# A change to a kernel

A Trainium2 kernel in raw Bass. Each change is traced through the code before it is run; then its result is given, and at the end why.

## The inputs

From the reference program:

~~~python
kernel_name = 'mk_adj_resnorm_d4_adj_r2_8dc669'
~~~

The reference program's inputs, by name, type and shape:

~~~text
x: float32 [32, 256, 256]
adj: float32 [32, 256, 256]
nodemask: bool [32, 256]
L0_gnn_W: float32 [256, 512]
L1_gnn_W1: float32 [256, 256]
L1_gnn_b1: float32 [256]
L1_gnn_W2: float32 [256, 256]
L1_gnn_b2: float32 [256]
L1_gnn_W3: float32 [256, 256]
L1_gnn_b3: float32 [256]
L2_gnn_W_qkv: float32 [256, 1536]
L2_gnn_W_out: float32 [512, 256]
L2_gnn_b_out: float32 [256]
L3_gnn_W_qk: float32 [128, 256]
L3_gnn_W_v: float32 [256, 256]
~~~

## The kernel

This version passes the check below. Parts that the changes do not touch are left out, as marked.

~~~python
from contextlib import ExitStack
import numpy as np
import concourse.bass as bass
from concourse import mybir
F32 = mybir.dt.float32
F32R = mybir.dt.float32r
ALU = mybir.AluOpType
ACT = mybir.ActivationFunctionType
AX = mybir.AxisListType
def graph_blocks_kernel(nc, x_d, adj_d, nodemask, xT_d, adjT_d, w0_d, w123_d, L1_b1, L1_b2, L1_b3, wqkv_d, wout_d,
                        L2_bout, w3_d, out):
    G, N, F = out.shape
# ... lines 13 to 29 left out
    with ctx:
# ... lines 31 to 34 left out
        def sems(name, n=2):
            return [sem(f"{name}_{i}") for i in range(n)]
# ... lines 37 to 73 left out
        x1_pre = sb("x1_pre", [P, NT, F])
        x1 = sb("x1", [P, NT, F])
# ... lines 76 to 78 left out
        x2_pre = sb("x2_pre", [P, NT, F])
        x2 = sb("x2", [P, NT, F])
# ... lines 81 to 92 left out
        x3_pre = sb("x3_pre", [P, NT, F])
        x3 = sb("x3", [P, NT, F])
# ... lines 95 to 106 left out
        x4_pre = sb("x4_pre", [P, NT, F])
        y_sb = sb("y_sb", [P, 2, NT, F])
        wout_raw = y_sb.rearrange("p b t f -> p (b t) f")
# ... lines 110 to 114 left out
        def hid_of(g):
            return x3_pre if g == 1 else hid
# ... lines 117 to 119 left out
        mv = sb("mv", [P, 4, NT, 2])
# ... lines 121 to 148 left out
            return ap.rearrange("p (a b) -> p a b", a=2)
        dma_w0, dma_w123 = sems("dma_w0"), sems("dma_w123", 3)
        (dma_mask, dma_w3, dma_wqkv, dma_wout, dma_biases) = (
            sem(n) for n in ("dma_mask", "dma_w3", "dma_wqkv", "dma_wout", "dma_biases"))
        dma_x, dma_adj, dma_mask_row, dma_out = (sems(n) for n in ("dma_x", "dma_adj", "dma_mask_row", "dma_out"))
        dma_xT, dma_adjT = sems("dma_xT"), sems("dma_adjT")
        pool_const, pool_ident = sem("pool_const"), sem("pool_ident")
        pool_var, pool_rstd = sems("pool_var", 4), sems("pool_rstd", 4)
        pool_minus, pool_centre = sems("pool_minus"), sems("pool_centre")
        act_x3, act_y = sem("act_x3"), sem("act_y")
        (pe_mask, pe_w0, pe_w3, pe_xT, pe_adjT, pe_sup0, pe_self, pe_agg, pe_gcn, pe_x2T, pe_v,
         pe_qk, pe_scores, pe_probT, pe_pv, pe_y, pe_x3T, pe_proj3, pe_adjk, pe_gate_row, pe_gate_col) = (
            sem(n) for n in ("pe_mask", "pe_w0", "pe_w3", "pe_xT", "pe_adjT", "pe_sup0", "pe_self", "pe_agg",
                             "pe_gcn", "pe_x2T", "pe_v", "pe_qk", "pe_scores", "pe_probT", "pe_pv",
                             "pe_y", "pe_x3T", "pe_proj3", "pe_adjk", "pe_gate_row", "pe_gate_col"))
        pe_sup, pe_hid = sems("pe_sup", 3), sems("pe_hid")
        (act_w, act_mask, act_mask_fp, act_xT, act_adjT, act_deg, act_exp_adj, act_minus_big, act_sup0, act_self,
         act_x1_hi, act_x2T, act_v, act_qk, act_exp, act_probT, act_oT, act_x3T, act_qkv3, act_gate_exp,
         act_gate_col) = (
            sem(n) for n in ("act_w", "act_mask", "act_mask_fp", "act_xT", "act_adjT", "act_deg", "act_exp_adj",
                             "act_minus_big", "act_sup0", "act_self", "act_x1_hi", "act_x2T", "act_v", "act_qk",
                             "act_exp", "act_probT", "act_oT", "act_x3T", "act_qkv3", "act_gate_exp",
                             "act_gate_col"))
        act_sup, act_hid, act_hid_hi = sems("act_sup", 3), sems("act_hid"), sems("act_hid_hi")
# ... lines 173 to 185 stand in the diff
        def nth(g, p):
            return min(PAIRS * g + p + 1, PAIRS * G)
        def nth2(g, p, i):
            return min(2 * (PAIRS * g + p) + i + 1, 2 * PAIRS * G)
        def live(g):
# ... lines 191 to 202 stand in the diff
            def fetch(dst, src, g, semaphore):
                sp.dma_start(dst[:, g % 2], src[bass.ds(g, 1)].rearrange("g p n f -> (g p) n f")) \
                    .then_inc(semaphore[g % 2], 16)
            def load_x(g):
                fetch(xT_sb, xT_d, g, dma_xT)
            def load_adjT(g):
                fetch(adjT_sb, adjT_d, g, dma_adjT)
            def load_adj(g):
                fetch(adj_sb, adj_d, g, dma_adj)
            def load_nodes(g):
                fetch(x_sb, x_d, g, dma_x)
                sp.dma_start(mask_row[:, g % 2], nodemask[bass.ds(g, 1)].broadcast_to([P, N])) \
                    .then_inc(dma_mask_row[g % 2], 16)
            def load_rest(g):
                load_adjT(g)
                load_adj(g)
                load_nodes(g)
            def load(g):
                reuse(sp, dve_x1_pre, once(g - 2))
                reuse(sp, dve_adjT, once(g - 2))
                reuse(sp, dve_xT, once(g - 2))
                reuse(sp, dve_adj_sum, once(g - 2))
                reuse(sp, act_deg, once(g - 2))
                reuse(sp, dve_extra, once(g - 2))
                reuse(sp, act_minus_big, once(g - 2))
                load_x(g)
# ... lines 229 to 235 stand in the diff
            load_x(0)
            def load_w0(half):
                sp.dma_start(w0_raw[:, :, (1 - half) * F:(2 - half) * F], w0_d[half]).then_inc(dma_w0[half], 16)
            def load_w123(i):
                sp.dma_start(w123_raw[:, i], w123_d[i]).then_inc(dma_w123[i], 16)
            load_w0(0)
            load_w0(1)
            load_adjT(0)
            load_x(1)
            load_adj(0)
            load_w123(0)
            load_nodes(0)
            load_adjT(1)
            load_w123(1)
            load_w123(2)
            sp.dma_start(b1_col[:, :], L1_b1.rearrange("(k p) -> p k", p=P), allow_slow_non_contiguous=True) \
                .then_inc(dma_biases, 16)
            sp.dma_start(b2_col[:, :], L1_b2.rearrange("(k p) -> p k", p=P), allow_slow_non_contiguous=True) \
                .then_inc(dma_biases, 16)
            sp.dma_start(b3_row[:, :], L1_b3.rearrange("(a f) -> a f", a=1).broadcast_to([P, F])) \
                .then_inc(dma_biases, 16)
            sp.dma_start(bout_row[:, :], L2_bout.rearrange("(a f) -> a f", a=1).broadcast_to([P, F])) \
                .then_inc(dma_biases, 16)
            load_adj(1)
            load_nodes(1)
            sp.dma_start(wqkv_raw[:, :, :], wqkv_d).then_inc(dma_wqkv, 16)
            sp.dma_start(wout_raw[:, :, :], wout_d).then_inc(dma_wout, 16)
            sp.dma_start(w3_raw[:, :, :], w3_d).then_inc(dma_w3, 16)
            for k in range(2, G + 6):
                if live(k):
                    load(k)
                if live(k - 6):
                    store(k - 6)
            for b in range(2):
                sp.wait_ge(dma_out[b], 16 * (G // 2))
        @block.gpsimd
        def _(pool):
            nc.gpsimd.memset(one[:, :], 1.0)
            nc.gpsimd.memset(eps[:, :], LN_EPS)
            nc.gpsimd.memset(minus_half[:, :], -0.5).then_inc(pool_const, 1)
            nc.gpsimd.memset(ident[:, :], 0.0).then_inc(pool_ident, 1)
            pool.wait_ge(pool_ident, 1)
            nc.gpsimd.affine_select(out=ident[:, :], in_=ident[:, :], compare_op=ALU.not_equal, fill=1.0,
                                    base=0, pattern=[[-1, P]], channel_multiplier=1).then_inc(pool_ident, 1)
            pool.wait_ge(pool_const, 1)
            def norm_rstd(k, g):
                if not live(g):
                    return
                pool.wait_ge(dve_mv[k], once(g))
                nc.gpsimd.tensor_tensor(mv[:, k, :, 1], mv[:, k, :, 1], eps[:, :], ALU.add) \
                    .then_inc(pool_var[k], 1)
# ... lines 287 to 293 stand in the diff
                    pool.wait_ge(pool_rstd[k], once(g))
                    nc.gpsimd.tensor_tensor(centre[:, k - 2], minus_mean[:, k - 2], rstd[:, k], ALU.mult) \
                        .then_inc(pool_centre[k - 2], 1)
            def slot(s):
                norm_rstd(3, s - 4)
                norm_rstd(1, s)
                norm_rstd(2, s - 2)
                norm_rstd(0, s + 1)
            def first_graphs():
                norm_rstd(0, 0)
                norm_rstd(0, 1)
                norm_rstd(1, 0)
                norm_rstd(0, 2)
                norm_rstd(1, 1)
                norm_rstd(1, 2)
                norm_rstd(2, 0)
                norm_rstd(0, 3)
                norm_rstd(2, 1)
                norm_rstd(1, 3)
                norm_rstd(0, 4)
                norm_rstd(3, 0)
                norm_rstd(1, 4)
                norm_rstd(2, 2)
                norm_rstd(0, 5)
# ... lines 318 to 327 left out
        def _(act):
            def copy(dst, src, scale=1.0):
                return nc.scalar.activation(dst, src, ACT.Copy, scale=scale)
            def weight_hi(dst, src):
                return copy(dst, src).then_inc(act_w, 1)
# ... lines 333 to 366 left out
            def degrees(g):
# ... lines 368 to 370 left out
                reuse(act, dve_rdeg, once(g - 1))
# ... lines 372 to 375 left out
            def adj_exp(g):
# ... lines 377 to 379 left out
                reuse(act, dve_extra, once(g - 1))
# ... lines 381 to 392 left out
            def sup0_hi(g):
# ... lines 394 to 399 left out
                else:
                    reuse(act, pe_gcn, once(g - 1))
                    act.wait_ge(pe_sup0, once(g))
                copy(sup_of(g)[0][:, :, :], halves(bank(SUP0))).then_inc(act_sup0, 1)
            def self_copy(g):
# ... lines 405 to 407 left out
                reuse(act, dve_agg, once(g - 1))
                copy(self_part[:, :, :], halves(bank(SELF))).then_inc(act_self, 1)
            def x1_hi(g):
                if not live(g):
                    return
                act.wait_ge(dve_x[0], once(g))
                copy(fT_of(g)[0][:, :, :], x1[:, :, :]).then_inc(act_x1_hi, 1)
# ... lines 415 to 466 left out
                if not live(g):
                    return
                act.wait_ge(pe_pv, nth(g, p))
                copy(oT[0][:, p], bank(PV[p])[:, 0:N]).then_inc(act_oT, 1)
            def x3_hi(g):
                if not live(g):
                    return
                act.wait_ge(pe_x3T, once(g))
                copy(x3T[0][:, :, :], halves(bank(X3T))).then_inc(act_x3T, 1)
            def tail_qkv(g):
                if not live(g):
                    return
                act.wait_ge(pe_proj3, once(g))
                copy(qkv3[:, :, :], bank2(PROJ3)[:, :, 0:L3C]).then_inc(act_qkv3, 1)
            def gate_exps(g):
                if not live(g):
                    return
                act.wait_ge(dve_gate_shift, once(g))
                nc.scalar.activation(gate_exp[:, :], bank(GATE_ROW)[0:1, 0:N], ACT.Exp, bias=gate_shift[:, :],
                                     scale=-1.0, accum_out=gate_sum[:, :]).then_inc(act_gate_exp, 1)
            def gate_column(g):
                if not live(g):
                    return
# ... lines 490 to 496 stand in the diff
                    reuse(act, dve_x4_pre, once(g - 1))
                if k == 3:
                    reuse(act, dma_out[g % 2], 16 * (g // 2))
                src, dst = ((x3_pre, x3), (x4_pre, y_sb[:, g % 2]))[k - 2]
                for t in range(NT):
                    last = nc.scalar.activation(dst[:, t], src[:, t], ACT.Identity,
                                                bias=centre[:, k - 2, t:t + 1], scale=rstd[:, k, t:t + 1])
                last.then_inc(act_y if k == 3 else act_x3, 1)
            def slot(s):
                probs_t(s - 3, 2, 0)
                probs_t(s - 3, 2, 1)
                hidden(0, s - 1)
                hidden_hi(0, s - 1)
                probs_t(s - 3, 3, 0)
                probs_t(s - 3, 3, 1)
                out_hi(s - 3, 2)
                x_hi(s)
                degrees(s)
                exps(s - 2, 0, 0)
                out_hi(s - 3, 3)
                gate_exps(s - 4)
                sup_hi(1, s - 1)
                exps(s - 2, 0, 1)
                qk_hi(s - 2, 2)
                exps(s - 2, 1, 0)
                hidden(1, s - 1)
                hidden_hi(1, s - 1)
                adj_exp(s)
                exps(s - 2, 1, 1)
                mask_bias(s - 1)
                adj_hi(s)
                norm_apply(3, s - 5)
                sup_hi(2, s - 1)
                sup0_hi(s)
                values(s - 2)
                self_copy(s)
                qk_hi(s - 2, 3)
                gate_column(s - 4)
                probs_t(s - 2, 0, 0)
                probs_t(s - 2, 0, 1)
                probs_t(s - 2, 1, 0)
                probs_t(s - 2, 1, 1)
                x2_hi(s - 1)
                norm_apply(2, s - 3)
# ... lines 541 to 548 stand in the diff
                sup_hi(0, s)
                tail_qkv(s - 3)
                out_hi(s - 2, 1)
                qk_hi(s - 1, 1)
            def first_graphs():
                x_hi(0)
                w0_hi(0)
                w0_hi(1)
                adj_hi(0)
                sup0_hi(0)
                x_hi(1)
                degrees(0)
                self_copy(0)
                mask_bias(0)
                adj_exp(0)
                adj_hi(1)
                w123_hi(0)
                w123_hi(1)
                sup0_hi(1)
                self_copy(1)
                x1_hi(0)
                degrees(1)
                w123_hi(2)
                adj_exp(1)
# ... lines 573 to 656 left out
                norm_apply(2, 0)
                x3_hi(0)
# ... lines 659 to 673 left out
                x_hi(4)
                hidden_hi(0, 3)
                out_hi(1, 2)
                out_hi(1, 3)
                adj_hi(4)
                gate_exps(0)
                sup_hi(1, 3)
                exps(2, 0, 0)
                exps(2, 0, 1)
                exps(2, 1, 0)
                exps(2, 1, 1)
                qk_hi(2, 2)
                hidden(1, 3)
                hidden_hi(1, 3)
                self_copy(4)
                adj_exp(4)
                sup_hi(2, 3)
                mask_bias(3)
                sup0_hi(4)
                values(2)
                qk_hi(2, 3)
                gate_column(0)
                probs_t(2, 0, 0)
                probs_t(2, 0, 1)
# ... lines 698 to 706 stand in the diff
                out_hi(2, 1)
                exps(2, 3, 0)
                qk_hi(3, 0)
                exps(2, 3, 1)
                sup_hi(0, 4)
                tail_qkv(1)
                qk_hi(3, 1)
            def last_graphs():
                probs_t(G - 2, 2, 0)
                probs_t(G - 2, 2, 1)
                probs_t(G - 2, 3, 0)
                probs_t(G - 2, 3, 1)
                qk_hi(G - 1, 2)
                norm_apply(3, G - 4)
                exps(G - 1, 0, 0)
                out_hi(G - 2, 2)
                exps(G - 1, 0, 1)
                out_hi(G - 2, 3)
                exps(G - 1, 1, 0)
                exps(G - 1, 1, 1)
                gate_exps(G - 3)
                qk_hi(G - 1, 3)
                probs_t(G - 1, 0, 0)
                gate_column(G - 3)
                probs_t(G - 1, 0, 1)
                probs_t(G - 1, 1, 0)
# ... lines 733 to 745 stand in the diff
                probs_t(G - 1, 2, 1)
                probs_t(G - 1, 3, 0)
                probs_t(G - 1, 3, 1)
                out_hi(G - 1, 2)
# ... lines 750 to 762 stand in the diff
                slot(s)
            last_graphs()
        @block.vector
        def _(dve):
            V_ = nc.vector
            def f32(ap):
                return ap.bitcast(F32)
            def lo(dst, src, hi_part):
                return V_.tensor_tensor(dst, src, f32(hi_part), ALU.subtract)
            def weight_lo(dst, src, hi_part, number, last=True):
                dve.wait_ge(act_w, number)
                step = lo(dst, src, hi_part)
                if last:
                    step.then_inc(dve_w, 1)
            def wqkv_lo(k):
                for i in range(3):
                    weight_lo(wqkv[1][:, k, i].rearrange("p (h d) -> p h d", d=D),
                              wqkv_raw[:, k].rearrange("p (h i d) -> p i h d", i=3, d=D)[:, i],
                              wqkv[0][:, k, i].rearrange("p (h d) -> p h d", d=D), W_QKV + k, last=i == 2)
            def w0_lo(half):
                cols = slice((1 - half) * F, (2 - half) * F)
                weight_lo(w0[1][:, :, cols], w0_raw[:, :, cols], w0[0][:, :, cols], W0 + half)
            def w123_lo(i):
                weight_lo(w123[1][:, i], w123_raw[:, i], w123[0][:, i], W1 + i)
# ... lines 787 to 790 left out
            def norm_sums(k, src):
                for t in range(NT):
                    last = V_.bn_stats(out=bn[:, k, t], in_=src[:, t])
                last.then_inc(dve_bn[k], 1)
            def norm_stats(k, g):
                if not live(g):
                    return
                if k == 0:
                    dve.wait_ge(dve_x1_pre, once(g))
                if k == 1:
                    dve.wait_ge(dve_x2_pre, once(g))
                if k == 2:
                    dve.wait_ge(dve_x3_pre, once(g))
                if k == 3:
                    dve.wait_ge(dve_x4_pre, once(g))
                norm_sums(k, (x1_pre, x2_pre, x3_pre, x4_pre)[k])
            def norm_mean(k, g):
                if not live(g):
                    return
                dve.wait_ge(dve_bn[k], once(g))
                for t in range(NT):
                    last = V_.bn_aggr(out=mv[:, k, t], in_=bn[:, k, t])
                last.then_inc(dve_mv[k], 1)
            def norm_apply(k, g):
# ... lines 815 to 825 stand in the diff
                dve.wait_ge(act_xT, once(g))
                lo(fT_of(g)[1][:, :, :], xT_sb[:, g % 2], fT_of(g)[0][:, :, :]).then_inc(dve_xT, 1)
            def adj_lo(g):
                if not live(g):
                    return
                dve.wait_ge(act_adjT, once(g))
                lo(adjT[1][:, g % ADJS], adjT_sb[:, g % 2], adjT[0][:, g % ADJS]).then_inc(dve_adjT, 1)
            def degrees(g):
                if not live(g):
                    return
                dve.wait_ge(act_deg, once(g))
                V_.tensor_scalar(rdeg[:, :], deg[:, :], DEG_EPS, None, ALU.max).then_inc(dve_deg, 1)
                dve.wait_ge(dve_deg, once(g))
                V_.reciprocal(rdeg[:, :], rdeg[:, :]).then_inc(dve_rdeg, 1)
            def adj_sum(g):
                if not live(g):
                    return
                dve.wait_ge(act_exp_adj, once(g))
                V_.tensor_tensor(exp_adj[:, :, :], exp_adj[:, :, :], adj_sb[:, g % 2], ALU.add) \
                    .then_inc(dve_adj_sum, 1)
            def adj_extra(g):
                if not live(g):
                    return
# ... lines 849 to 851 left out
                reuse(dve, dve_prob, nth2(g - 2, 3, 1))
# ... lines 853 to 863 left out
            def aggregate(g):
# ... lines 865 to 869 left out
                for t in range(NT):
                    last = V_.scalar_tensor_tensor(out=x1_pre[:, t], in0=bank(AGG)[:, t * F:(t + 1) * F],
# ... lines 872 to 874 left out
            def relu_residual(g):
# ... lines 876 to 879 left out
                V_.scalar_tensor_tensor(out=x1_pre[:, :, :], in0=x1_pre[:, :, :], scalar=0.0, in1=x_sb[:, g % 2],
                                        op0=ALU.max, op1=ALU.add).then_inc(dve_x1_pre, 1)
            def bias_sum(dst, src, row):
                return V_.tensor_tensor(dst, src, row[:, :].unsqueeze(1).broadcast_to([P, NT, F]), ALU.add)
            def x1_bias(g):
# ... lines 885 to 888 left out
                bias_sum(x1_b3[:, :, :], x1[:, :, :], b3_row).then_inc(dve_x1_b3, 1)
            def x2_bias(g):
                if not live(g):
                    return
                bias_sum(x2_bout[:, g % 2], x2[:, :, :], bout_row).then_inc(dve_x2_bout, 1)
            def x1_lo(g):
# ... lines 895 to 897 left out
                lo(fT_of(g)[1][:, :, :], x1[:, :, :], fT_of(g)[0][:, :, :]).then_inc(dve_x1_lo, 1)
            def sup_lo(layer, g):
# ... lines 900 to 902 left out
                lo(sup_of(g)[1][:, :, :], halves(bank(SUP[layer])), sup_of(g)[0][:, :, :]).then_inc(dve_sup[layer], 1)
            def hidden_lo(layer, g):
# ... lines 905 to 907 left out
                lo(hidT_of(g)[1][:, :, :], hid_of(g)[:, :, :], hidT_of(g)[0][:, :, :]).then_inc(dve_hid[layer], 1)
            def gcn_out(g):
# ... lines 910 to 912 left out
                V_.tensor_tensor(x2_pre[:, :, :], halves(bank(GCN)), x1_b3[:, :, :], ALU.add) \
                    .then_inc(dve_x2_pre, 1)
            def x2_lo(g):
                if not live(g):
                    return
                dve.wait_ge(act_x2T, once(g))
                lo(x2T[1][:, :, :], halves(bank(X2T)), x2T[0][:, :, :]).then_inc(dve_x2T, 1)
# ... lines 920 to 934 left out
                last.then_inc(dve_scores, 1)
            def recip_sums(g, p):
                if not live(g):
                    return
                dve.wait_ge(act_exp, nth2(g, p, 1))
                dve.wait_ge(act_exp, nth2(g, p, 0))
                V_.reciprocal(rsum[:, p % 2], psum_exp[:, p % 2]).then_inc(dve_rsum, 1)
            def probs(g, p, h):
                if not live(g):
                    return
                if h == 0:
                    dve.wait_ge(dve_rsum, nth(g, p))
                for i in range(NT):
                    last = V_.scalar_tensor_tensor(out=prob[:, p % 2, i, h], in0=prob[:, p % 2, i, h],
                                                   scalar=rsum[:, p % 2, h, i:i + 1], in1=extra[:, g % 2, i],
                                                   op0=ALU.mult, op1=ALU.add)
                last.then_inc(dve_prob, 1)
            def out_lo(g, p):
                if not live(g):
                    return
                dve.wait_ge(act_oT, nth(g, p))
                lo(oT[1][:, p], bank(PV[p])[:, 0:N], oT[0][:, p]).then_inc(dve_oT, 1)
            def attention_out(g):
# ... lines 958 to 964 stand in the diff
            def x3_lo(g):
                if not live(g):
                    return
                dve.wait_ge(act_x3T, once(g))
                lo(x3T[1][:, :, :], halves(bank(X3T)), x3T[0][:, :, :]).then_inc(dve_x3T, 1)
            def tail_k(g):
                if not live(g):
                    return
                dve.wait_ge(act_qkv3, once(g))
                V_.tensor_copy(k3[:, :, 0], qkv3[:, :, D:2 * D]).then_inc(dve_k3_hi, 1)
                dve.wait_ge(dve_k3_hi, once(g))
                lo(k3[:, :, 1], qkv3[:, :, D:2 * D], k3[:, :, 0]).then_inc(dve_k3, 1)
            def tail_gate(g):
                if not live(g):
                    return
                dve.wait_ge(pe_adjk, once(g))
                for t in range(NT):
                    last = V_.tensor_tensor_reduce(
                        out=gate_junk[:, t], in0=bank(ADJK)[:, t * P:(t + 1) * P].rearrange("p (a d) -> p a d", a=2),
                        in1=qkv3[:, t, 0:D].unsqueeze(1).broadcast_to([P, 2, D]), scale=-QK_SCALE, scalar=0.0,
                        op0=ALU.mult, op1=ALU.add, accum_out=minus_gate[:, t:t + 1])
                last.then_inc(dve_gate, 1)
            def gate_maximum(g):
                if not live(g):
                    return
                dve.wait_ge(pe_gate_row, once(g))
                V_.tensor_reduce(gate_shift[:, :], bank(GATE_ROW)[0:1, 0:N], AX.X, ALU.min).then_inc(dve_gate_shift, 1)
            def gate_probs(g):
                if not live(g):
                    return
                dve.wait_ge(act_gate_exp, once(g))
                V_.reciprocal(gate_rsum[:, :], gate_sum[:, :]).then_inc(dve_gate_rsum, 1)
                dve.wait_ge(dve_gate_rsum, once(g))
                V_.tensor_scalar(gate_prob[:, :], gate_exp[:, :], gate_rsum[:, :], None, ALU.mult) \
                    .then_inc(dve_gate_prob, 1)
            def tail_out(g):
# ... lines 1001 to 1008 stand in the diff
                                                   op0=ALU.mult, op1=ALU.add)
                last.then_inc(dve_x4_pre, 1)
            def slot(s):
                scores(s - 4, 0, 0)
                hidden_lo(0, s - 3)
                scores(s - 4, 0, 1)
                out_lo(s - 5, 2)
                gate_maximum(s - 6)
                x1_bias(s - 3)
                out_lo(s - 5, 3)
                gate_probs(s - 6)
                scores(s - 4, 1, 0)
                sup_lo(1, s - 3)
                x_lo(s - 2)
                scores(s - 4, 1, 1)
                recip_sums(s - 4, 0)
                qk_lo(s - 4, 2)
                probs(s - 4, 0, 0)
                probs(s - 4, 0, 1)
                degrees(s - 2)
                hidden_lo(1, s - 3)
                adj_sum(s - 2)
                recip_sums(s - 4, 1)
                probs(s - 4, 1, 0)
                attention_out(s - 5)
                adj_lo(s - 2)
                sup_lo(2, s - 3)
                norm_stats(2, s - 5)
                probs(s - 4, 1, 1)
                gcn_out(s - 3)
                sup0_lo(s - 2)
                norm_mean(2, s - 5)
                norm_stats(1, s - 3)
                norm_mean(1, s - 3)
                aggregate(s - 2)
                relu_residual(s - 2)
                norm_apply(1, s - 3)
                qk_lo(s - 4, 3)
                tail_out(s - 6)
                norm_stats(0, s - 2)
# ... lines 1049 to 1056 stand in the diff
                x3_lo(s - 5)
                out_lo(s - 4, 0)
                recip_sums(s - 4, 2)
                x1_lo(s - 2)
                probs(s - 4, 2, 0)
                qk_lo(s - 3, 0)
                probs(s - 4, 2, 1)
                recip_sums(s - 4, 3)
                tail_k(s - 5)
                sup_lo(0, s - 2)
                out_lo(s - 4, 1)
                norm_mean(3, s - 6)
                probs(s - 4, 3, 0)
                probs(s - 4, 3, 1)
                x2_bias(s - 3)
                qk_lo(s - 3, 1)
                tail_gate(s - 5)
                adj_extra(s - 2)
            def first_graphs():
                x_lo(0)
                w0_lo(0)
                w0_lo(1)
                adj_lo(0)
                sup0_lo(0)
# ... lines 1081 to 1088 left out
                norm_apply(0, 0)
# ... lines 1090 to 1105 left out
                norm_apply(0, 1)
# ... lines 1107 to 1115 left out
                norm_apply(1, 0)
# ... lines 1117 to 1119 left out
                x2_lo(0)
# ... lines 1121 to 1146 left out
                norm_apply(0, 2)
# ... lines 1148 to 1155 left out
                norm_apply(1, 1)
# ... lines 1157 to 1159 left out
                x2_lo(1)
# ... lines 1161 to 1173 left out
            def last_graphs():
# ... lines 1175 to 1205 left out
                norm_apply(1, G - 2)
# ... lines 1207 to 1213 left out
                norm_apply(0, G - 1)
                x2_lo(G - 2)
# ... lines 1216 to 1265 left out
                norm_apply(1, G - 1)
# ... lines 1267 to 1269 left out
                x2_lo(G - 1)
# ... lines 1271 to 1281 left out
                qk_lo(G - 1, 0)
                qk_lo(G - 1, 1)
                out_lo(G - 2, 1)
                tail_k(G - 3)
                scores(G - 1, 0, 0)
                qk_lo(G - 1, 2)
                scores(G - 1, 0, 1)
                tail_gate(G - 3)
                scores(G - 1, 1, 0)
                out_lo(G - 2, 2)
                scores(G - 1, 1, 1)
                recip_sums(G - 1, 0)
                gate_maximum(G - 3)
                out_lo(G - 2, 3)
                probs(G - 1, 0, 0)
                probs(G - 1, 0, 1)
                recip_sums(G - 1, 1)
                attention_out(G - 2)
                gate_probs(G - 3)
                probs(G - 1, 1, 0)
                probs(G - 1, 1, 1)
                qk_lo(G - 1, 3)
                norm_stats(2, G - 2)
                tail_out(G - 3)
# ... lines 1306 to 1311 stand in the diff
                x3_lo(G - 2)
                norm_stats(3, G - 3)
                probs(G - 1, 2, 0)
                probs(G - 1, 2, 1)
                recip_sums(G - 1, 3)
                norm_mean(3, G - 3)
                probs(G - 1, 3, 0)
                probs(G - 1, 3, 1)
                tail_k(G - 2)
                out_lo(G - 1, 0)
                out_lo(G - 1, 1)
                tail_gate(G - 2)
                out_lo(G - 1, 2)
# ... lines 1325 to 1335 stand in the diff
                tail_k(G - 1)
# ... lines 1337 to 1345 stand in the diff
            last_graphs()
        @block.tensor
        def _(pe):
            mm = nc.tensor.matmul
            HI, LO = 0, 1
            ALL = ((0, 0), (0, 1), (1, 0))
            LEFT_LATE = (((0, 0), (0, 1)), ((1, 0),))
            RIGHT_LATE = (((0, 0), (1, 0)), ((0, 1),))
            def product(dst, terms, passes=ALL, opens=True, closes=True):
                steps = [(left[a], right[b]) for left, right in terms for a, b in passes]
                for n, (left, right) in enumerate(steps):
                    last = mm(dst, left, right, start=opens and n == 0, stop=closes and n == len(steps) - 1)
                return last
            def cut(parts, *index):
                return [a[index] for a in parts]
            A = slice(None)
            def block_of(i, size=P):
                return slice(i * size, (i + 1) * size)
            def transpose_tiles(dst, src):
                for r in range(2):
                    for t in range(2):
                        last = nc.tensor.transpose(dst[:, r * N + t * P:r * N + (t + 1) * P],
                                                   src[:, t, block_of(r)], ident[:, :])
# ... lines 1369 to 1372 left out
            def nodes_product(dst, left, right, part, late=LEFT_LATE):
                for t in range(NT):
                    last = product(dst[:, t * F:(t + 1) * F],
# ... lines 1376 to 1387 left out
            def support0(g, part):
                if not live(g):
                    return
                if part == HI:
                    weights(g, W0)
                    reuse(pe, act_oT, nth(g - 3, 3))
                    pe.wait_ge(act_xT, once(g))
                    reuse(pe, dve_oT, nth(g - 3, 3))
# ... lines 1396 to 1400 left out
            def self_product(g):
# ... lines 1402 to 1405 left out
                reuse(pe, act_self, once(g - 1))
# ... lines 1407 to 1409 left out
            def aggregate(g, part):
                if not live(g):
                    return
                if part == HI:
# ... lines 1414 to 1416 left out
                    reuse(pe, dve_scores, nth2(g - 2, 0, 1))
# ... lines 1418 to 1422 left out
            def mix(g, part):
                if not live(g):
                    return
                if part == HI:
                    pe.wait_ge(act_x1_hi, once(g))
                    reuse(pe, dve_x2_pre, once(g - 1))
# ... lines 1429 to 1433 left out
            def support(layer, g, part):
                if not live(g):
                    return
                if part == HI:
                    weights(g, W1 + layer)
                    if layer == 2:
                        reuse(pe, dve_qk, nth(g - 1, layer))
# ... lines 1441 to 1444 left out
                else:
                    if layer == 1:
                        pe.wait_ge(dve_hid[0], once(g))
                    if layer == 2:
                        pe.wait_ge(dve_hid[1], once(g))
# ... lines 1450 to 1452 left out
            def hidden(layer, g, part):
                if not live(g):
                    return
                if part == HI:
                    pe.wait_ge(act_sup[layer], once(g))
                    if layer == 0:
                        weights(g, W1)
                        reuse(pe, act_qkv3, once(g - 3))
                else:
                    pe.wait_ge(dve_sup[layer], once(g))
# ... lines 1463 to 1468 left out
            def gcn_out(g, part):
# ... lines 1470 to 1473 left out
                else:
                    pe.wait_ge(dve_sup[2], once(g))
# ... lines 1476 to 1478 left out
            def x2_transpose(g):
                if not live(g):
                    return
                pe.wait_ge(dve_x[1], once(g))
                transpose_tiles(bank(X2T), x2).then_inc(pe_x2T, 1)
# ... lines 1484 to 1501 left out
            def qk(g, p):
# ... lines 1503 to 1505 left out
                if (p, g) == (2, 31):
                    reuse(pe, act_qkv3, once(g - 2))
                    pe.wait_ge(dve_x2T, once(g))
                else:
                    pe.wait_ge(dve_x2T, once(g))
                    if p == 1:
                        reuse(pe, dve_oT, nth(g - 1, p - 1))
                    if p == 2:
                        reuse(pe, act_oT, nth(g - 1, p))
                        reuse(pe, dve_oT, nth(g - 1, p))
# ... lines 1516 to 1521 left out
            def scores(g, p):
# ... lines 1523 to 1527 left out
                else:
                    pe.wait_ge(dve_qk, nth(g, p))
                    if p == 0:
                        reuse(pe, act_probT, nth2(g - 1, p + 2, 1))
                    if p == 1:
                        reuse(pe, dve_oT, nth(g - 1, p))
                    if p == 3:
                        pe.wait_ge(act_probT, nth2(g, p - 3, 1))
                    if p == 2:
                        reuse(pe, act_gate_col, once(g - 2))
# ... lines 1538 to 1546 left out
            def probs_t(g, p, h):
# ... lines 1548 to 1551 left out
                else:
# ... lines 1553 to 1560 left out
                    if p == 3 and h == 1:
                        reuse(pe, act_qkv3, once(g - 1))
# ... lines 1563 to 1578 left out
                    if p == 2:
                        pe.wait_ge(act_hid[0], once(g + 2))
                for k in range(NT):
                    for h in range(2):
                        last = mm(bank(PV[p])[h * D:(h + 1) * D, 0:N], v_sb[:, k, (2 * p + h) * D:(2 * p + h + 1) * D],
                                  probT[:, p % 2, h, k], start=k == 0, stop=k == NT - 1)
                last.then_inc(pe_pv, 1)
            def project_out(g, part):
                if not live(g):
                    return
                if part == HI:
                    weights(g, W_OUT)
                    pe.wait_ge(dve_oT, nth(g, 2))
                    pe.wait_ge(dve_oT, nth(g, 1))
                    pe.wait_ge(dve_oT, nth(g, 0))
                else:
                    pe.wait_ge(dve_oT, nth(g, 3))
                for t in range(NT):
                    last = product(bank(Y)[:, t * F:(t + 1) * F],
                                   [(cut(oT, A, p, block_of(t)), cut(wout, A, p)) for p in ((0, 1, 2), (3,))[part]],
                                   opens=part == HI and t == 0, closes=part == LO and t == NT - 1)
                if part == LO:
                    last.then_inc(pe_y, 1)
            def x3_transpose(g):
# ... lines 1603 to 1609 stand in the diff
                    return
                if part == HI:
                    weights(g, W_LAST)
                    pe.wait_ge(act_x3T, once(g))
                    pe.wait_ge(dve_scores, nth2(g + 1, 3, 1))
                else:
                    pe.wait_ge(dve_x3T, once(g))
                for t in range(NT):
                    last = product(bank(PROJ3 + t)[:, 0:L3C],
                                   [(cut(x3T, A, k, block_of(t)), cut(w3, A, k)) for k in range(FT)],
                                   LEFT_LATE[part], opens=part == HI, closes=part == LO)
                if part == LO:
                    last.then_inc(pe_proj3, 1)
            def tail_adj_k(g):
                if not live(g):
                    return
                pe.wait_ge(dve_k3, once(g))
                for t in range(NT):
                    at = t * P
                    for k in range(NT):
                        mm(bank(ADJK)[:, at:at + 2 * D], adjT[0][:, g % ADJS, k, block_of(t)],
                           k3[:, k].rearrange("p a d -> p (a d)"), start=k == 0, stop=False)
                    for k in range(NT):
                        last = mm(bank(ADJK)[:, at:at + D], adjT[1][:, g % ADJS, k, block_of(t)], k3[:, k, 0],
# ... lines 1634 to 1643 left out
            def gate_column(g):
                if not live(g):
                    return
                pe.wait_ge(dve_gate_prob, once(g))
# ... lines 1648 to 1942 left out
~~~

## The check

Each version is built for the chip and then run in the instruction-level simulator with its race detector on. The run must end, and the outputs must be finite and agree with the reference within bounds. A version can fail by a data race, a semaphore race, a deadlock, NaN or inf, wrong values, a read of memory that it has not written, or a refusal by the build. The simulator fills memory that was never written with NaN and refuses most reads of bytes that still belong to an earlier tile.

## Change 1, to the kernel above

~~~diff
--- before.py
+++ after.py
@@ -173,13 +173,13 @@
         (dve_w, dve_xT, dve_adjT, dve_deg, dve_rdeg, dve_adj_sum, dve_extra, dve_sup0, dve_agg, dve_x1_pre,
          dve_x1_b3, dve_x1_lo, dve_x2_pre, dve_x2_bout, dve_x2T, dve_qk, dve_scores, dve_rsum, dve_prob, dve_oT,
          dve_x3_pre, dve_x3T, dve_k3_hi, dve_k3, dve_gate,
-         dve_gate_shift, dve_gate_rsum, dve_gate_prob, dve_x4_pre) = (
+         dve_gate_shift, dve_gate_rsum, dve_gate_prob, dve_x4_pre, dve_y) = (
             sem(n) for n in ("dve_w", "dve_xT", "dve_adjT", "dve_deg", "dve_rdeg", "dve_adj_sum", "dve_extra",
                              "dve_sup0", "dve_agg", "dve_x1_pre", "dve_x1_b3", "dve_x1_lo", "dve_x2_pre",
                              "dve_x2_bout", "dve_x2T", "dve_qk", "dve_scores", "dve_rsum", "dve_prob", "dve_oT",
                              "dve_x3_pre", "dve_x3T", "dve_k3_hi", "dve_k3", "dve_gate", "dve_gate_shift",
-                             "dve_gate_rsum", "dve_gate_prob", "dve_x4_pre"))
-        dve_sup, dve_hid, dve_x = sems("dve_sup", 3), sems("dve_hid"), sems("dve_x")
+                             "dve_gate_rsum", "dve_gate_prob", "dve_x4_pre", "dve_y"))
+        dve_sup, dve_hid, dve_x = sems("dve_sup", 3), sems("dve_hid"), sems("dve_x", 3)
         dve_bn, dve_mv = sems("dve_bn", 4), sems("dve_mv", 4)
         def once(g):
             return min(g + 1, G)
@@ -191,12 +191,23 @@
             return 0 <= g < G
         def loaded(g):
             return 16 * (g // 2 + 1)
+        def x3_done(eng, g):
+            if g < ACT_X3:
+                reuse(eng, act_x3, once(g))
+            else:
+                eng.wait_ge(dve_x[2], g - ACT_X3 + 1)
+        def y_done(eng, g):
+            if g < ACT_Y:
+                reuse(eng, act_y, once(g))
+            else:
+                eng.wait_ge(dve_y, g - ACT_Y + 1)
         def reuse(eng, semaphore, n):
             if n > 0:
                 eng.wait_ge(semaphore, n)
         W0, W1, W2, W3TH, W_QKV, W_OUT, W_LAST = 1, 3, 4, 5, 6, 8, 9
         BIAS_DMAS = 4
         FIRST, LAST = 5, G + 1
+        ACT_X3, ACT_Y = G - 2, G - 3
         block = ctx.enter_context(nc.Block())
         @block.sync
         def _(sp):
@@ -229,7 +240,7 @@
                 load_rest(g)
             def store(g):
                 b = g % 2
-                sp.wait_ge(act_y, once(g))
+                y_done(sp, g)
                 sp.dma_start(out_d[bass.ds(g, 1)].rearrange("g p n f -> (g p) n f"), y_sb[:, b]) \
                     .then_inc(dma_out[b], 16)
             sp.dma_start(mask_all_u8[:, :], nodemask).then_inc(dma_mask, 16)
@@ -287,7 +298,7 @@
                 pool.wait_ge(pool_var[k], once(g))
                 nc.gpsimd.tensor_tensor(rstd[:, k], mv[:, k, :, 1], minus_half[:, :], ALU.pow) \
                     .then_inc(pool_rstd[k], 1)
-                if k >= 2:
+                if k >= 2 and g < (ACT_X3, ACT_Y)[k - 2]:
                     nc.gpsimd.tensor_scalar(minus_mean[:, k - 2], mv[:, k, :, 0], -1.0, None, ALU.mult) \
                         .then_inc(pool_minus[k - 2], 1)
                     pool.wait_ge(pool_minus[k - 2], once(g))
@@ -490,7 +501,7 @@
                 act.wait_ge(pe_gate_col, once(g))
                 copy(gate_col[:, :], bank(GATE_COL)[:, 0:NT]).then_inc(act_gate_col, 1)
             def norm_apply(k, g):
-                if not live(g):
+                if not live(g) or g >= (ACT_X3 if k == 2 else ACT_Y):
                     return
                 act.wait_ge(pool_centre[k - 2], once(g))
                 if k == 2:
@@ -541,8 +552,8 @@
                 exps(s - 2, 2, 0)
                 exps(s - 2, 2, 1)
                 out_hi(s - 2, 0)
+                x3_hi(s - 3)
                 x1_hi(s)
-                x3_hi(s - 3)
                 exps(s - 2, 3, 0)
                 qk_hi(s - 1, 0)
                 exps(s - 2, 3, 1)
@@ -698,9 +709,9 @@
                 x2_hi(3)
                 probs_t(2, 1, 0)
                 probs_t(2, 1, 1)
+                norm_apply(2, 1)
                 exps(2, 2, 0)
                 exps(2, 2, 1)
-                norm_apply(2, 1)
                 x3_hi(1)
                 x1_hi(4)
                 out_hi(2, 0)
@@ -733,13 +744,11 @@
                 probs_t(G - 1, 1, 1)
                 exps(G - 1, 2, 0)
                 exps(G - 1, 2, 1)
-                norm_apply(2, G - 2)
                 x3_hi(G - 2)
                 exps(G - 1, 3, 0)
                 values(G - 1)
                 exps(G - 1, 3, 1)
                 tail_qkv(G - 2)
-                norm_apply(3, G - 3)
                 out_hi(G - 1, 0)
                 out_hi(G - 1, 1)
                 probs_t(G - 1, 2, 0)
@@ -750,13 +759,10 @@
                 out_hi(G - 1, 3)
                 gate_exps(G - 2)
                 gate_column(G - 2)
-                norm_apply(2, G - 1)
                 x3_hi(G - 1)
                 tail_qkv(G - 1)
-                norm_apply(3, G - 2)
                 gate_exps(G - 1)
                 gate_column(G - 1)
-                norm_apply(3, G - 1)
             masks()
             first_graphs()
             for s in range(FIRST, LAST):
@@ -815,11 +821,15 @@
                 if not live(g):
                     return
                 dve.wait_ge(pool_rstd[k], once(g))
-                src, dst = ((x1_pre, x1), (x2_pre, x2))[k]
+                src, dst = ((x1_pre, x1), (x2_pre, x2), (x3_pre, x3), (x4_pre, y_sb[:, g % 2]))[k]
+                if k == 2:
+                    dve.wait_ge(dve_x4_pre, once(g - 1))
+                if k == 3:
+                    dve.wait_ge(dma_out[g % 2], 16 * (g // 2))
                 for t in range(NT):
                     last = V_.tensor_scalar(dst[:, t], src[:, t], mv[:, k, t, 0:1], rstd[:, k, t:t + 1],
                                             ALU.subtract, ALU.mult)
-                last.then_inc(dve_x[k], 1)
+                last.then_inc(dve_y if k == 3 else dve_x[k], 1)
             def x_lo(g):
                 if not live(g):
                     return
@@ -958,7 +968,7 @@
                 if not live(g):
                     return
                 dve.wait_ge(pe_y, once(g))
-                reuse(dve, act_x3, once(g - 1))
+                x3_done(dve, g - 1)
                 dve.wait_ge(dve_x2_bout, once(g))
                 V_.tensor_tensor(x3_pre[:, :, :], halves(bank(Y)), x2_bout[:, g % 2], ALU.add) \
                     .then_inc(dve_x3_pre, 1)
@@ -1001,8 +1011,8 @@
                 if not live(g):
                     return
                 dve.wait_ge(act_gate_col, once(g))
-                reuse(dve, act_y, once(g - 1))
-                dve.wait_ge(act_x3, once(g))
+                y_done(dve, g - 1)
+                x3_done(dve, g)
                 for t in range(NT):
                     last = V_.scalar_tensor_tensor(out=x4_pre[:, t], in0=qkv3[:, t, 2 * D:L3C],
                                                    scalar=gate_col[:, t:t + 1], in1=x3[:, t],
@@ -1049,8 +1059,8 @@
                 norm_mean(0, s - 2)
                 scores(s - 4, 2, 0)
                 scores(s - 4, 2, 1)
+                x2_lo(s - 3)
                 norm_apply(0, s - 2)
-                x2_lo(s - 3)
                 scores(s - 4, 3, 0)
                 scores(s - 4, 3, 1)
                 norm_stats(3, s - 6)
@@ -1306,6 +1316,7 @@
                 norm_mean(2, G - 2)
                 scores(G - 1, 2, 0)
                 scores(G - 1, 2, 1)
+                norm_apply(2, G - 2)
                 scores(G - 1, 3, 0)
                 scores(G - 1, 3, 1)
                 recip_sums(G - 1, 2)
@@ -1325,11 +1336,13 @@
                 out_lo(G - 1, 3)
                 gate_maximum(G - 2)
                 x2_bias(G - 1)
+                norm_apply(3, G - 3)
                 gate_probs(G - 2)
                 attention_out(G - 1)
                 norm_stats(2, G - 1)
                 norm_mean(2, G - 1)
                 tail_out(G - 2)
+                norm_apply(2, G - 1)
                 x3_lo(G - 1)
                 norm_stats(3, G - 2)
                 norm_mean(3, G - 2)
@@ -1337,9 +1350,11 @@
                 tail_gate(G - 1)
                 gate_maximum(G - 1)
                 gate_probs(G - 1)
+                norm_apply(3, G - 2)
                 tail_out(G - 1)
                 norm_stats(3, G - 1)
                 norm_mean(3, G - 1)
+                norm_apply(3, G - 1)
             first_graphs()
             for s in range(FIRST, LAST):
                 slot(s)
@@ -1603,7 +1618,7 @@
                 if not live(g):
                     return
                 pe.wait_ge(dve_scores, nth2(g + 1, 2, 1))
-                pe.wait_ge(act_x3, once(g))
+                x3_done(pe, g)
                 transpose_tiles(bank(X3T), x3).then_inc(pe_x3T, 1)
             def tail_project(g, part):
                 if not live(g):
~~~

### Trace

**Step 1. The hunks in order.**
1. Adds `dve_y` and a third `dve_x` semaphore.
2. Adds `x3_done`, `y_done`, `ACT_X3 = G - 2` and `ACT_Y = G - 3`.
3. `store` waits through `y_done`.
4. Pool skips `minus_mean` and `centre` for the late graphs.
5. ACT `norm_apply` returns for those graphs.
6. ACT slot: `x3_hi(s - 3)` goes before `x1_hi(s)`.
7. ACT `first_graphs`: `norm_apply(2, 1)` goes before `exps(2, 2, 0)`.
8. ACT `last_graphs`: five `norm_apply` calls removed.
9. DVE `norm_apply` gains k = 2 and 3, on `x3`, `y_sb`, `dma_out` and `dve_x4_pre`.
10. `attention_out` and `tail_out` use the new waits.
11. DVE slot: `x2_lo(s - 3)` goes before `norm_apply(0, s - 2)`.
12. DVE `last_graphs`: five calls added.
13. PE `x3_transpose` uses `x3_done`.

**Step 2. Names and semaphore numbers.** The literal `(p, g) == (2, 31)` suggests G = 32, so ACT_X3 = 30 and ACT_Y = 29. The helpers are closures called only inside the blocks, after `ACT_X3, ACT_Y` is assigned. The printed list holds about 136 semaphores, and two more stay below the 256 on the core, of which some are reserved.

**Step 3. Does each increment meet its waits?** ACT's slot range ends at s = 32, giving `norm_apply(2, 29)` and `norm_apply(3, 27)`; `last_graphs` keeps `norm_apply(3, G - 4)`, graph 28. So `act_x3` ends at 30 and `act_y` at 29. `x3_done(29)` needs `act_x3` 30, and `x3_done(30)`, `x3_done(31)` need `dve_x[2]` 1 and 2. `y_done(28)` needs `act_y` 29, and graphs 29, 30, 31 need `dve_y` 1, 2, 3. DVE issues exactly k = 2 for G-2, G-1 and k = 3 for G-3, G-2, G-1. All numbers match, and each semaphore has one incrementing engine.

**Step 4. Is x3 overwritten while in use?** `norm_apply(2, 30)` runs `dve.wait_ge(dve_x4_pre, once(g - 1))`, value 30, from `tail_out(29)`, which is earlier on DVE. That call had waited `x3_done(dve, 29)`, so ACT's write of `x3` had landed. PE's transpose of graph 29 feeds `pe_x3T`, `act_x3T`, `pe_proj3`, `act_qkv3`, `dve_k3`, the gate and `act_gate_col`, on which `tail_out(29)` waits. For graph 31 the wait is 31, and `tail_out(G - 2)` stands directly before the call. The write is ordered behind every reader.

**Step 5. x3_pre, mv and rstd.** `pool_rstd[2]` at 31 follows `dve_mv[2]` 31, hence `dve_bn` and `dve_x3_pre`. `attention_out(31)` waits `dve_x[2]` 1 before replacing `x3_pre`, and `norm_mean(2, G - 1)` comes later still. Could Pool overwrite `rstd[:, 2]` while ACT reads it for graph 29? Pool needs `dve_mv[2]` 31, behind `attention_out(30)`, which waits `act_x3` 30. The k = 3 row is held in the same manner: `tail_out(29)` waits `act_y` 29. Pool's last read of `mv` for `minus_mean` precedes `centre`, so the same ACT increments cover it. DVE never reads `centre`.

**Step 6. y_sb and the stores.** Graph 29 waits `dma_out[1]` at 16*14 = 224, the fourteen stores 1 to 27. Graph 30 waits `dma_out[0]` at 240, stores 0 to 28. Graph 31 waits `dma_out[1]` at 240, stores 1 to 29. The Trainium skill, "DMA: Bandwidth & Descriptors", warns that two DMAs in flight on one semaphore can fill each other's count. Here store 29 needs `dve_y` 1, which follows the wait for 224, and store 31 needs `dve_y` 3, which follows the wait for 240. The counts are exact.

**Step 7. Can DVE stall in `last_graphs`?** `norm_apply(2, G - 2)` needs Pool's graph 30. Pool's slot 32 runs `norm_rstd(3, 28)` first; its statistics must precede `tail_out(29)`, since that waits `y_done(28)`, and `tail_out(29)` precedes the new call. `norm_apply(3, G - 3)` needs Pool's `norm_rstd(3, G - 3)`, and `norm_mean(3, G - 3)` is earlier on DVE. Its store 27 needs `act_y` 28, from ACT slot 32. `norm_apply(2, G - 1)` follows `norm_mean(2, G - 1)`. `norm_apply(3, G - 2)` follows its mean, comes before `tail_out(G - 1)`, and needs store 28, supplied by the retained ACT `norm_apply(3, G - 4)`. The last call follows its own mean and store 29. Pool's order (3,29), (2,31), (3,30), (3,31) agrees. The left-out lines hold Pool's loop bounds, so this uses the printed slot body.

**Step 8. ACT after the removals.** `x3_hi(G - 2)` waits `pe_x3T` 31; PE waits `dve_x[2]` 1 and `scores(G - 1, 2, 1)`. Both stand on DVE before `scores(G - 1, 3, 0)`, and ACT's preceding exps need only scores already issued. For graph 31, PE waits `dve_x[2]` 2, met before DVE's `x3_lo(G - 1)`.

**Step 9. `norm_apply(2, 1)` moved earlier.** It needs `dve_x4_pre` 1 and `pool_centre[0]` 2. DVE slot 6 runs `norm_mean(2, 1)` and `tail_out(0)` before `scores(2, 2, 0)`. What those need from ACT, such as `gate_column(0)`, `qk_hi(2, 3)` and the exps for pairs 0 and 1, is issued earlier on ACT. No cycle appears.

**Step 10. DVE swap.** With DVE slot s+2, `x2_lo(s - 1)` now precedes `norm_apply(0, s)`. It waits `act_x2T` from ACT `x2_hi(s - 1)`, which already stood before `x1_hi(s)`. If PE had placed `mix(s)` before `x2_transpose(s - 1)`, the earlier ACT order would already have locked. The transpose needs `dve_x[1]`, issued earlier on DVE. The swap leaves each operation's own waits in place.

**Step 11. ACT swap.** `x1_hi(s)` now stands behind `x3_hi(s - 3)`. A cycle would need PE `mix(s, HI)` ahead of `x3_transpose(s - 3)`. DVE runs `x3_lo(s - 5)` before `x1_lo(s - 2)`, so the transpose must be ahead of whatever PE work waits for `dve_x1_lo`. That does not place it against the HI half. PE's slot order is in the left-out lines and remains open. The transpose's printed inputs, `scores(s - 2, 2, 1)` and ACT `norm_apply(2, s - 3)`, both precede `norm_apply(0, s)` and `x1_hi(s)` in their queues, and ACT's start-up already has `x3_hi(1)` before `x1_hi(4)`. Nothing printed forms the cycle.

**Step 12. Operands and values.** `tensor_scalar` with two `[P, 1]` fp32 scalars in SBUF is the form already used for k = 0 and 1. `(x - mean) * rstd` equals `x * rstd + centre` up to rounding.

**Step 13. Weighing.** The forecast is a pass. The riskiest new access is DVE's write of `y_sb`, closed by `dve.wait_ge(dma_out[g % 2], 16 * (g // 2))`. The remaining risk is a deadlock from the unseen PE order in step 11.

Verdict before the run: it passes the check (chance of passing: 84 in 100).

### Result

The version passed the check. It also gave the right result on a Trainium2 chip.

## Why change 1 passed

A near version failed with a data race:

~~~text
RaceCondition: Single-core race (core 0)
WRITE(mv) without proper synchronization with prior op READ(mv) which is Pool instruction #389, but this WRITE is only synchronized with Pool instructions through #388.
Prior Instruction I-1268 :  PL TensorScalarPtr out=[dt.float32@minus_mean_set+2:[[4, 128], [1, 2]]] in=[dt.float32@mv_set+12:[[16, 128], [2, 2]], -1] op0=AluOpType.mult reverse0=False op1=AluOpType.bypass reverse1=False apply_transpose=False is_tensor_scalar_addr=False is_scalar_tensor_tensor=False is_tensor_tensor_scan=False negate_second_output=False  update:S[pool_minus_1]++1
[cut]
~~~

From that version to this one:

~~~diff
--- before.py
+++ after.py
@@ -299,5 +299,5 @@
                 nc.gpsimd.tensor_tensor(rstd[:, k], mv[:, k, :, 1], minus_half[:, :], ALU.pow) \
                     .then_inc(pool_rstd[k], 1)
-                if k >= 2:
+                if k >= 2 and g < (ACT_X3, ACT_Y)[k - 2]:
                     nc.gpsimd.tensor_scalar(minus_mean[:, k - 2], mv[:, k, :, 0], -1.0, None, ALU.mult) \
                         .then_inc(pool_minus[k - 2], 1)
~~~

The weakest place is Pool's read of `mv` once DVE takes over the late graphs. For graphs left on ACT, `norm_apply` waits on `pool_centre[k - 2]`. That follows the `minus_mean` read, and `act_y` or `act_x3` carries the order to DVE before its next `bn_aggr` write of the same `mv` row.

For late graphs DVE waits only on `pool_rstd[k]`. This covers the `pow` that reads `mv[:, k, :, 1]`, but nothing Pool issues after it. The guard `if k >= 2 and g < (ACT_X3, ACT_Y)[k - 2]:` makes that `pow` Pool's last read of `mv` there, so the wait suffices.

The near version kept `if k >= 2:`. Its message names a Pool read at `mv_set+12`, which is k = 3 (3 * NT * 2 with NT = 2), writing `minus_mean_set+2`. The write of `mv` was synchronized only through #388, likely the `pow`, while the read is #389. The writer is not printed; it is likely `norm_mean(3, G - 1)`, since before `norm_mean(3, G - 2)` DVE also waits in `norm_apply(2, G - 1)` for a `pool_rstd[2]` that Pool issues after the k = 3 work of graph G - 3.

The rule comes from the message and the code: a semaphore on one Pool instruction does not cover a later one. Of DVE's new writes, the one to `y_sb` is held by `dve.wait_ge(dma_out[g % 2], 16 * (g // 2))` and the one to `x3` by `dve.wait_ge(dve_x4_pre, once(g - 1))`.

The trace in hindsight. The recounts agree: 136 semaphores before the change, final `act_x3` 30 and `act_y` 29, and `dma_out` waits of 224, 240 and 240.

Steps 3, 6 and 7 carry the pass, but step 5 closes the deciding risk only in part. "so the same ACT increments cover it" holds for graphs that ACT still normalises. For late rows no ACT increment exists. Step 1 lists that Pool skips `minus_mean` there, but the trace never draws from it that `pool_rstd` then covers Pool's last read of `mv`. The final step names `y_sb` as riskiest instead.

The result settles the open doubt of step 11 over PE's left-out order: no deadlock. Step 7 also rested on unseen Pool loop bounds, and step 2 took G = 32 from a literal.

To carry over. When a consumer moves to another engine and waits on an earlier semaphore of the producer, check every read the producer issues after that increment against the consumer engine's next write of the same buffer.
